# A change to a kernel

A Trainium2 kernel in Tile. Each change is traced through the code before it is run; then its result is given, and at the end why.

## The inputs

From the reference program:

~~~python
kernel_name = 'mk_hybrid_d1_jaxref_r8_484a71'
~~~

The reference program's inputs, by name, type and shape:

~~~text
L0_attn_a_x: float32 [4, 256, 512]
L0_attn_a_w_attn: float32 [1536, 512]
L0_attn_a_w_proj: float32 [512, 512]
L0_attn_a_adapter_wte: float32 [10, 512]
L0_attn_a_gating: float32 [1]
L0_attn_b_in_proj_w: float32 [18560, 512]
L0_attn_b_conv_w: float32 [10240, 1, 4]
L0_attn_b_conv_b: float32 [10240]
L0_attn_b_dt_bias: float32 [128]
L0_attn_b_A_log: float32 [128]
L0_attn_b_D: float32 [128]
L0_attn_b_norm_w: float32 [8192]
L0_attn_b_out_w: float32 [512, 8192]
L0_ffn_weight: float32 [512, 512]
L0_ffn_bias: float32 [512]
L0_ffn_centroids: float32 [64, 512]
L0_ffn_assignments: int32 [512]
~~~

## The kernel

This version passes the check below. Parts that the changes do not touch are left out, as marked.

~~~python
from contextlib import ExitStack
import numpy as np
import concourse.bass as bass
import concourse.tile as tile
from concourse import mybir
from concourse._compat import with_exitstack
F32 = mybir.dt.float32
F32R = mybir.dt.float32r
BF16 = mybir.dt.bfloat16
I32 = mybir.dt.int32
U32 = mybir.dt.uint32
AF = mybir.ActivationFunctionType
ALU = mybir.AluOpType
AX = mybir.AxisListType
PSUM = bass.MemoryType.PSUM
DRAM = bass.MemoryType.DRAM
P = 128
B, L, C = 4, 256, 512
NT = B * L
TT = NT // P
Q = 64
KC = C // P
NH, HD = 32, 16
NA = 10
H, PD, N, G = 128, 64, 128, 8
INTER = H * PD
NB = INTER // P
GB = NB // G
# ... lines 29 to 38 stand in the diff
NCOL = _at
NCOL_KEEP = COLS["ident"][1]
NCOL_ATTN = COLS["bdv"][1]
def constants():
    c = np.zeros((P, NCOL), np.float32)
    def put(name, v):
# ... lines 45 to 51 stand in the diff
        / np.float32(10000.0) ** (np.arange(0, HD, 2, dtype=np.float32) / np.float32(HD))
    ).astype(np.float32)
    angle = np.outer(np.arange(L, dtype=np.float32), theta).astype(np.float32)
    cos, sin = np.cos(angle), np.sin(angle)
    table = np.stack([np.concatenate([cos, cos], 1), np.concatenate([-sin, sin], 1)], 1)
    table = np.stack([table * np.float32(0.25), table], 1).astype(np.float32)
    put("rot", table.reshape(2, P, -1).transpose(1, 0, 2).reshape(P, -1))
    put("bdk", (r[:, None] // NA == np.arange(2)[None, :]).astype(np.float32))
    put("bdv", (np.arange(80)[:, None] // NA == r[None, :] // HD).astype(np.float32))
    put("idx", r[:, None].astype(np.float32))
    return c
@with_exitstack
def hybrid_kernel(
    ctx: ExitStack,
    tc: tile.TileContext,
    x_in, cst, wq, wk, wv, wte, wproj, gating,
    win, wdt, wout, nw, cw, cb, dskip, dtb, alog,
    ffw, ffb, asg, out,
):
    nc = tc.nc
    load = nc.sync.dma_start
# ... lines 73 to 76 left out
    ident = con.bitcast(F32)
# ... lines 78 to 83 left out
    def split(hl, v, engine=nc.vector):
        nc.scalar.copy(hl[0], v)
        engine.tensor_tensor(hl[1], v, hl[0].bitcast(F32), ALU.subtract)
    def mm3(o, ls, rs, first=True, last=True):
# ... lines 88 to 99 left out
    class Norm:
# ... lines 101 to 107 left out
        def root(self, a, b):
            r = self.rstd[:, a:b]
            ins = nc.scalar.activation(r, self.mv[:, a:b, 1], AF.Sqrt, bias=eps)
            nc.vector.reciprocal(r, r)
            return ins.ins
# ... lines 113 to 120 left out
        def scale(self, t, xn):
# ... lines 122 to 125 left out
        def turn(self, xn, tr, xs):
            for k in range(KC):
                nc.tensor.transpose(tr[:, k, :], xn[:, k * P : (k + 1) * P], ident)
            split(xs, tr)
        def turned(self, t, xn, tr, xs):
            self.scale(t, xn)
            self.turn(xn, tr, xs)
    class Feed:
        def __init__(self, name, w1, p2):
# ... lines 135 to 139 left out
            idx = t("i", [NCL, 1])
# ... lines 141 to 149 left out
        def weights(self, k, engine=nc.vector):
# ... lines 151 to 153 left out
        def tile(self, t, xs, halves):
            for j in range(2):
                self.products(xs, j, halves[j])
            self.chosen(t, halves)
# ... lines 158 to 160 left out
        def chosen(self, t, halves):
            p2 = self.p2
# ... lines 163 to 191 left out
    def attention(later):
        with ExitStack() as es:
            inner = ExitStack()
            pool = lambda name, bufs, **kw: es.enter_context(tc.tile_pool(name=name, bufs=bufs, **kw))
            w1 = pool("a_w", 1)
            p1 = pool("a1", 1)
            p2 = pool("a2", 2)
            p3 = pool("a3", 3)
            ps = pool("a_m", 3, space=PSUM)
# ... lines 201 to 204 left out
            rot = col("rot").rearrange("p (c f s d) -> p c f s d", c=2, f=2, s=2)
# ... lines 206 to 219 left out
            def normed(norm, t):
                xn = p1.tile([P, C], F32, name="axn", tag="axn")
                tr = ps.tile([P, KC, P], F32, name="tr", tag="m")
# ... lines 223 to 225 left out
            def projected(xs, w, where):
                pq = where[0].tile([P, C], F32, name="pq", tag=where[1])
                mm3(pq, [[v[:, k, :] for v in xs] for k in range(KC)],
                    [[v[:, k, :] for v in w] for k in range(KC)])
                return pq
# ... lines 231 to 264 left out
            AW = 8 * NA
# ... lines 266 to 361 left out
            def scores(b, u):
                qT, kT = turned_[b, u // 2]
                rs = state[b]["rs"]
                es_ = [p2.tile([P, 4, (c + 1) * P], F32, name=f"e{c}", tag=f"e{c}") for c in range(2)]
                made, tops = [], []
                for c in (1, 0):
                    n = (c + 1) * P
                    pair = [ps_s.tile([P, 2, n], F32, name="sc", tag="sc") for _ in range(2)]
                    for j in range(2):
                        blk = (u % 2) * 2 + j
                        for pr in range(2):
                            rows = slice(64 * pr, 64 * pr + 64)
                            nc.tensor.matmul(
                                pair[pr][:, j, :], qT[rows, blk, c * P : (c + 1) * P],
                                kT[rows, blk, :n], start=(j == 0), stop=False,
                            )
                    made += [(c, pr, sc) for pr, sc in enumerate(pair)]
                for c, pr, sc in made:
                    n = (c + 1) * P
                    nc.tensor.matmul(
                        sc[:, :, n - P :], identb, negb.unsqueeze(1).to_broadcast([P, 2, P]),
                        start=False, stop=True,
                    )
                    nm = p3.tile([P, 2], F32, name="nmx", tag="nmx", bufs=4)
                    nc.vector.tensor_reduce(nm, sc, AX.X, ALU.max, negate=True)
                    tops.append(nm)
                yield
                for (c, pr, sc), nm in zip(made, tops):
                    for j in range(2):
                        h = 4 * u + 2 * j + pr
                        nc.scalar.activation(
                            es_[c][:, 2 * j + pr, :], sc[:, j, :], AF.Exp,
                            bias=nm[:, j : j + 1], accum_out=rs[:, c, h : h + 1],
                        )
                all_es[8 * b + u] = es_
                yield
            def turn(es_):
                e0, e1 = (
                    p2.tile([P, 4, (2 - c) * P], F32, name=f"eT{c}", tag=f"eT{c}") for c in range(2)
                )
                for src, k, dst in (
                    (es_[0], 0, e0[:, :, :P]), (es_[1], 0, e0[:, :, P:]), (es_[1], 1, e1)
                ):
                    pt = ps.tile([P, 4, P], F32, name="ptr", tag="m")
                    for j in range(4):
                        nc.tensor.transpose(pt[:, j, :], src[:, j, k * P : (k + 1) * P], ident)
                    nc.scalar.copy(dst, pt) if src is es_[0] else nc.vector.tensor_copy(dst, pt)
                return e0, e1
            def weigh(b, u, eT):
                v = vs[b % 2]
                py = ps_y.tile([P, L], F32, name="py", tag="py")
                for j in range(4):
                    h = 4 * u + j
                    nc.tensor.matmul(
                        py[32 * j : 32 * j + 32, :], v[:, 0, h * HD : h * HD + 32], eT[0][:, j, :],
                        start=True, stop=False,
                    )
                for j in range(4):
                    h = 4 * u + j
                    nc.tensor.matmul(
                        py[32 * j : 32 * j + 32, P:], v[:, 1, h * HD : h * HD + 32], eT[1][:, j, :],
                        start=False, stop=True,
                    )
                ys = p2.tile([P, L], F32, name="ys")
                nc.vector.tensor_copy(ys, py)
                return ys
# ... lines 428 to 473 left out
            def closed(b, ks):
# ... lines 475 to 479 left out
                for k in ks:
                    y = st["y"][:, :, k * P : (k + 1) * P]
                    tr = ps.tile([P, L], F32, name="try2", tag="m")
# ... lines 483 to 490 left out
            def projected_out(b, c):
                po = ps.tile([P, C], F32, name="po", tag="m")
                cs = slice(c * P, (c + 1) * P)
# ... lines 494 to 496 left out
            def finished(b, c, po):
                t = 2 * b + c
                ins = nc.vector.tensor_tensor(x[:, t, :], x[:, t, :], po, ALU.add)
# ... lines 500 to 513 left out
            cs = p2.tile([P, NH, HD], F32, name="cs", tag="t1").rearrange("p h d -> p (h d)")
# ... lines 515 to 534 left out
            nc.gpsimd.tensor_copy(negb, col("neg"))
# ... lines 536 to 559 left out
            first = prepared(0)
# ... lines 561 to 573 left out
            with tc.manual_schedule(engines={nc.tensor.engine}):
                for i in range(n):
# ... lines 576 to 581 left out
                    scoring = scores(b, u)
# ... lines 583 to 619 left out
                    if i == 23:
                        inner.close()
                        feed = Feed("f", *(
                            later.enter_context(
                                tc.tile_pool(name=f"f{v}", bufs=v, side="right", reuse_waits="tile")
# ... lines 625 to 651 left out
                pos = [projected_out(b, c) for c in range(2)]
# ... lines 653 to 658 left out
                def turned_late(t):
                    tr = ps.tile([P, KC, P], F32, name="tr", tag="m")
# ... lines 661 to 665 left out
                halves = {t: [ps_s.tile([P, FH], F32, name="pd", tag="sc") for _ in range(2)] for t in xns}
# ... lines 667 to 673 left out
    def mixer(feed, later):
        with ExitStack() as es, ExitStack() as inner:
            pool = lambda name, bufs, **kw: es.enter_context(tc.tile_pool(name=name, bufs=bufs, **kw))
            inside = lambda name, bufs, **kw: inner.enter_context(tc.tile_pool(name=name, bufs=bufs, **kw))
            freed = {"reuse_waits": "tile"}
            w0 = pool("m0", 1, **freed)
            nw_s = w0.tile([P, NB], F32, name="nw_s")
            rg_s = [w0.tile([P, TT], F32, name=f"rg{i}") for i in range(2)]
            po_ = pool("mo", 2, **freed)
            ps = pool("m_m", 2, space=PSUM, **freed)
            w1 = inside("m1", 1, **freed)
            pw = inside("mw", 3, **freed)
            es_y, es_p = ExitStack(), ExitStack()
            ps_y = es_y.enter_context(tc.tile_pool(name="m_y", bufs=1, space=PSUM, side="right", **freed))
            ps_p = es_p.enter_context(tc.tile_pool(name="m_p", bufs=2, space=PSUM, **freed))
            NW = win.shape[0]
            raws, pieces = {}, {}
            xs = [w1.tile([P, KC, NT], F32R, name=f"mx{i}") for i in range(2)]
            def fetch(i):
                if i < NW and i not in raws:
                    raws[i] = pw.tile([P, KC, P], F32, name="wr", tag="wr", bufs=3)
                    load(raws[i], win[i])
            def prepare(i):
                for n in range(i, i + 3):
# ... lines 698 to 704 stand in the diff
            wdt_s = pw.tile([P, KC, P], F32, name="wdt_s", tag="wr", bufs=3)
# ... lines 706 to 713 stand in the diff
            prepare(1)
            cw_s = w1.tile([P, NB + 2 * G, 4], F32, name="cw_s")
            load(cw_s, cw)
# ... lines 717 to 723 stand in the diff
            feed.select(
                ps.tile([NCL, P], F32, name="cnt", tag="m"),
                ps_y.tile([P, B * L], F32, name="msk", tag="pyy")[:, :C],
            )
            first = [ps_p.tile([P, NT], F32, name="pp", tag="pp") for _ in range(2)]
            xns = {}
            def normalised(p):
                quarter = lambda j, n: project((wd, pieces[0])[j], first[j], slice(n * L, (n + 1) * L))
                if p > 0:
                    quarter(0, p - 1)
                if p < B:
                    for t in (2 * p, 2 * p + 1):
                        tr = ps.tile([P, KC, P], F32, name="tr", tag="m")
                        mnorm.turn(xns.pop(t), tr, [v[:, :, t * P : (t + 1) * P] for v in xs])
                if p > 0:
                    quarter(1, p - 1)
            for p in range(B):
                pin = {"pin": tc.keep_in_program_order} if p else {}
                ts = (2 * p, 2 * p + 1)
                if p == 0:
                    pin = {"pin": tc.keep_in_program_order}
# ... lines 745 to 747 left out
                    for t in ts:
# ... lines 749 to 752 left out
                        warmed(ps.tile([P, C], F32, name="warm", tag="m"), [x[:, t, :]])
                else:
                    for t in ts:
                        feed.take(t, **pin)
                    for t in ts:
                        mnorm.stats(t, **pin)
                    mnorm.root(2 * p, 2 * p + 2)
                    mnorm.shift(2 * p, 2 * p + 2)
                if p:
                    normalised(p - 1)
                for t in ts:
                    xns[t] = po_.tile([P, C], F32, name="mxn", tag="wo0", bufs=GB)
                    mnorm.scale_there(t, xns[t])
            normalised(B - 1)
            normalised(B)
            later.close()
            p2 = inside("m2", 2, **freed)
            cumd = dram.tile([H, NT], F32, name="cumd")
            col_t = w1.tile([P, H, TT], F32, name="col_t")
# ... lines 772 to 778 stand in the diff
            dtile = lambda n, j: [
                po_.tile([P, 512], F32, name=f"{n}{i}", tag=f"wo{j}", bufs=GB) for i in range(2)
            ]
            vs, es2, lgs, ss = dtile("dv", 0), dtile("de", 0), dtile("dl", 1), dtile("dsr", 1)
            for v, e, h in zip(vs, es2, hs):
                nc.scalar.activation(v, pp[:, h], AF.Identity, bias=dtb_s)
                nc.vector.scalar_tensor_tensor(e, v, -1.0, v, ALU.mult, ALU.min)
            for e in es2:
                nc.scalar.activation(e, e, AF.Exp)
            for e, lg in zip(es2, lgs):
                nc.scalar.activation(lg, e, AF.Ln, bias=ones[:, 0:1])
            for s, e in zip(ss, es2):
                nc.vector.tensor_scalar(s, e, 1.0 / 3.0, -0.5, ALU.mult, ALU.add)
                nc.vector.tensor_tensor(s, s, e, ALU.mult)
                nc.vector.scalar_tensor_tensor(s, s, 1.0, e, ALU.add, ALU.mult)
            pair = lambda v: v.rearrange("p (k u i) -> p k u i", u=2, i=Q)
            das, natural = dtile("dda", 1), dtile("dc", 0)
            dts, cums = (p2.tile([P, NT], F32, name=n, tag="x2", bufs=2) for n in ("ddt", "dcum"))
            suf = po_.tile([P, 512], F32, name="dsuf", tag="wo1", bufs=GB)
            for u, (s, e, lg, v, da, nat, h) in enumerate(zip(ss, es2, lgs, vs, das, natural, hs)):
# ... lines 799 to 801 left out
                apart = lambda t: t.rearrange("p (k i) -> p k i", i=Q)
# ... lines 803 to 813 left out
            for j in range(2):
                qs = slice(j * 4, j * 4 + 4)
                tr = ps.tile([P, 4, P], F32, name="trd", tag="m")
                for c in range(4):
                    nc.tensor.transpose(tr[:, c, :], cums[:, (4 * j + c) * P : (4 * j + c + 1) * P], ident)
                nc.scalar.copy(col_t[:, :, qs].rearrange("p h c -> p c h"), tr)
                tr = ps.tile([P, 2, P], F32, name="trs", tag="m")
                for c in range(2):
                    nc.tensor.transpose(tr[:, c, :], suf[:, (2 * j + c) * P : (2 * j + c + 1) * P], ident)
                nc.scalar.copy(end_t[:, :, j * 2 : j * 2 + 2].rearrange("p h c -> p c h"), tr)
                tr = ps.tile([P, 4, P], F32, name="trd", tag="m")
                for c in range(4):
                    nc.tensor.transpose(tr[:, c, :], dts[:, (4 * j + c) * P : (4 * j + c + 1) * P], ident)
                nc.scalar.activation(dt_t[:, qs, :], tr, AF.Relu)
            def piece(v, j, c, k=0, n=None):
                at, step = 4 * c + j * 7 + k * (1 + 2 * j), 1 + 2 * j
                n = 4 - c - k if n is None else n
                return v[:, at : at + (n - 1) * step + 1 : step, :]
            def pieces_of(v, at, step, n, pair):
# ... lines 833 to 843 stand in the diff
                )
                av = acc.rearrange("p (b t) -> p b t", b=B)
                pv = pp.rearrange("p (b t) -> p b t", b=B)
                for tap in range(3):
                    d = 3 - tap
                    nc.vector.scalar_tensor_tensor(
# ... lines 850 to 870 stand in the diff
                                o = (2 * u + j) * L + c * Q
                                nc.tensor.matmul(
# ... lines 873 to 934 stand in the diff
                    for c in range(4):
                        for u in range(2):
                            us = slice(u * Q, (u + 1) * Q)
                            for hh in range(2):
                                d = slice(hh * PD, (hh + 1) * PD)
                                nc.tensor.matmul(
                                    py[d, u, j * L + c * Q : (j + 1) * L].rearrange("p (k i) -> p k i", i=Q),
                                    xd[us, 4 * j + c, d], piece(es2[hh], j, c)[us],
# ... lines 943 to 999 stand in the diff
                mm3(po, [[v[:, k % 4, :] for v in hl] for k in ks], [wos[g][k] for k in ks],
                    half == 0, half == 1)
            def scaled(g, t, po):
                nc.vector.scalar_tensor_tensor(
                    x[:, t, :], po, rgs[g][:, t : t + 1], x[:, t, :], ALU.mult, ALU.add
                )
# ... lines 1006 to 1099 stand in the diff
            f1, f2 = pool("f1", 1, **freed), pool("f2", 2, **freed)
            feed = Feed("g", f1, f2)
            for k in range(KC):
                feed.weights(k)
            ov = out.rearrange("(t p) c -> p t c", p=P)
            turned_ = {}
            def fed(t):
                where = (ps_o, "po") if t == TT - 1 else (ps_d, "pd")
                feed.tile(
                    t, turned_.pop(t), [where[0].tile([P, FH], F32, name="pd", tag=where[1]) for _ in range(2)]
# ... lines 1110 to 1116 stand in the diff
                feed.norm.stats(t)
                rooted = feed.norm.root(t, t + 1)
                with tc.issue_after(rooted) if t == TT - 1 else ExitStack():
                    for n in range(*{TT - 2: (0, 0), TT - 1: (t - 2, t)}.get(t, (max(0, t - 1), t))):
                        fed(n)
                xn = f2.tile([P, C], F32, name="gxn", tag="gxn")
                tr = ps.tile([P, KC, P], F32, name="tr", tag="m")
                turned_[t] = [f2.tile([P, KC, P], F32R, name=f"gxs{j}", tag=f"gxs{j}", bufs=3) for j in range(2)]
                feed.norm.turned(t, xn, tr, turned_[t])
            primed(AF.Exp)
            fed(TT - 1)
            feed.select(ps.tile([NCL, P], F32, name="cnt", tag="m"), ps.tile([P, C], F32, name="msk", tag="m"))
            for t in range(TT):
                feed.take(t)
                load(ov[:, t, :], x[:, t, :])
    later = ExitStack()
    mixer(attention(later), later)
def arrange(inputs):
    f = {k[3:]: np.asarray(v) for k, v in inputs.items()}
    def turned(w):
        return np.ascontiguousarray(w.T.reshape(-1, P, w.shape[0]).transpose(1, 0, 2))
    wa = f["attn_a_w_attn"]
    wte = np.tile(f["attn_a_adapter_wte"], (8, 1))
    wi = f["attn_b_in_proj_w"]
    order = [2 * NB, 2 * NB + G]
# ... lines 1142 to 1151 stand in the diff
    cw = f["attn_b_conv_w"].reshape(-1, P, 4).transpose(1, 0, 2)
    a = {
        "x": f["attn_a_x"].reshape(NT, C),
        "cst": constants(),
        "wq": turned(wa[:C]),
        "wk": turned(wa[C : 2 * C]),
        "wv": turned(wa[2 * C :]),
        "wte": turned(wte),
        "wproj": turned(f["attn_a_w_proj"]),
        "gating": f["attn_a_gating"].reshape(1, 1),
        "win": win,
        "wdt": turned(wi[(2 * NB + 2 * G) * P :]),
        "wout": wo,
        "nw": f["attn_b_norm_w"].reshape(NB, P).T,
        "cw": cw,
        "cb": f["attn_b_conv_b"].reshape(-1, P).T,
        "dskip": np.repeat(f["attn_b_D"], PD).reshape(NB, P).T,
        "dtb": f["attn_b_dt_bias"].reshape(H, 1),
        "alog": f["attn_b_A_log"].reshape(H, 1),
        "ffw": turned(np.concatenate([f["ffn_centroids"], f["ffn_weight"]])).reshape(P, KC, 2, FH),
# ... lines 1172 to 1175 left out
def kernel(**inputs):
# ... lines 1177 to 1180 left out
    for name, a in arrange(inputs).items():
        arrays[f"in_{name}_dram"] = a
        args.append(
            nc.dram_tensor(
# ... lines 1185 to 1187 left out
    args.append(nc.dram_tensor("out_0_dram", (NT, C), F32, kind="ExternalOutput").ap())
# ... lines 1189 to 1192 left out
~~~

## The check

Each version is built for the chip and then run in the instruction-level simulator with its race detector on. The run must end, and the outputs must be finite and agree with the reference within bounds. A version can fail by a data race, a semaphore race, a deadlock, NaN or inf, wrong values, a read of memory that it has not written, or a refusal by the build. The simulator fills memory that was never written with NaN and refuses most reads of bytes that still belong to an earlier tile. Tile gives a tile its slot at its first write; tiles of one tag take their slots in the order in which the code first writes them, while other ready work may be reordered; a deadlock over slots is found when the kernel is built. The race detector takes semaphore waits and drains, with what follows from them, as order. Queue order serves between TensorE's matmuls and transposes, except in the row-tile case below; on another engine it does not order a compute instruction's write after an earlier compute instruction's read, whatever the distance. It also counts as data races, when nothing orders them, two engines on one PSUM bank and 32-partition quadrant, reads included; two matmuls from different row tiles of one tiling mode into one bank and quadrant; and two Pool instructions in which different Q7 cores both read or both write the same 16 partitions, the cores being counted from each operand's start partition. A wait on an engine's compute instruction covers its earlier compute instructions. Most reads of SBUF or PSUM bytes last written under another tensor's name are refused, padding included.

## Change 1, to the kernel above

~~~diff
--- before.py
+++ after.py
@@ -29,10 +29,11 @@
 NCL = 64
 FH = (NCL + C) // 2
 EPS = 1e-5
+NEXT = {3: "b", 4: "c"}
 COLS = {}
 _at = 0
 for _name, _w in (
-    ("ident", 128), ("neg", 128), ("rot", 128), ("bdk", 2), ("bdv", 128), ("idx", 1), ("past", 64),
+    ("ident", 128), ("neg", 128), ("rot", 128), ("bdk", 2), ("bdv", 128), ("idx", 1), ("tri", 256),
 ):
     COLS[_name] = (_at, _at + _w)
     _at += _w
@@ -45,7 +46,7 @@
         c[: v.shape[0], COLS[name][0] : COLS[name][1]] = v
     r = np.arange(P)
     put("ident", np.eye(P, dtype=np.float32))
-    put("past", np.where(np.arange(Q)[None, :] < r[:, None] % Q, -3e38, 0.0).astype(np.float32))
+    put("tri", (np.arange(L)[None, :] >= r[:, None] % Q).astype(np.float32))
     put("neg", np.where(r[None, :] > r[:, None], -1e30, 0.0).astype(np.float32))
     theta = (
         np.float32(1.0)
@@ -698,7 +699,17 @@
                     fetch(n)
                 if i < NW and i not in pieces:
                     pieces[i] = [pw.tile([P, KC, P], F32R, name=f"w{j}", tag=f"w{j}") for j in range(2)]
-                    split(pieces[i], raws.pop(i), nc.gpsimd if i < 5 else nc.vector)
+                    split(pieces[i], raws.pop(i), nc.gpsimd)
+            def upper_piece(i):
+                if i >= NW:
+                    return lambda: None
+                w = pieces[i] = [pw.tile([P, KC, P], F32R, name=f"w{j}", tag=f"w{j}") for j in range(2)]
+                r = raws.pop(i)
+                nc.scalar.copy(w[0], r)
+                def lower():
+                    nc.vector.tensor_tensor(w[1], r, w[0].bitcast(F32), ALU.subtract)
+                    fetch(i + 3)
+                return lower
             def project(w, pp, cols):
                 mm3(pp[:, cols], [[v[:, k, :] for v in w] for k in range(KC)],
                     [[v[:, k, cols] for v in xs] for k in range(KC)])
@@ -706,8 +717,8 @@
             load(wdt_s, wdt)
             wd = [pw.tile([P, KC, P], F32R, name=f"wd{i}", tag=f"w{i}") for i in range(2)]
             split(wd, wdt_s, nc.gpsimd)
-            past = w1.tile([P, Q], F32, name="past")
-            load(past, cst[:, COLS["past"][0] : COLS["past"][1]])
+            tri = w1.tile([P, L], F32, name="tri")
+            load(tri, cst[:, COLS["tri"][0] : COLS["tri"][1]])
             dtb_s = w1.tile([P, 1], F32, name="dtb_s")
             load(dtb_s, dtb)
             prepare(0)
@@ -717,7 +728,7 @@
             cb_s = w1.tile([P, NB + 2 * G], F32, name="cb_s")
             load(cb_s, cb)
             load(nw_s, nw)
-            nc.gpsimd.memset(w1.tile([P, 360], F32, name="fill1"), 0.0)
+            nc.gpsimd.memset(w1.tile([P, 168], F32, name="fill1"), 0.0)
             dh = w1.tile([P, NB], F32, name="dh")
             load(dh, dskip)
             mnorm = Norm("m")
@@ -772,7 +783,7 @@
             end_t = w1.tile([P, H, 4], F32, name="end_t")
             dt_t = w1.tile([P, TT, H], F32, name="dt_t")
             pp = first[0]
-            reset = p2.tile([P, NT], F32, name="reset", tag="sq")[:, :512]
+            reset = p2.tile([P, NT], F32, name="reset", tag="sq", bufs=1)[:, :512]
             nc.gpsimd.memset(reset, 1.0)
             nc.gpsimd.memset(reset.rearrange("p (c i) -> p c i", i=P)[:, :, 0:1], 0.0)
             hs = [slice(half * 512, half * 512 + 512) for half in range(2)]
@@ -833,11 +844,10 @@
                 r = v[:, at : at + (n - 1) * step + 1 : step, :]
                 part, *rest = [list(d) for d in r.ap]
                 return bass.AP(r.tensor, r.offset, [part, [pair * Q, 2], *rest])
-            silus = []
             def conv(pp, ch, inner):
                 acc = (
                     p2.tile([P, NT], F32, name="acc", tag="acc", bufs=1) if inner
-                    else po_.tile([P, NT], F32, name="bc", tag="gb", bufs=3)
+                    else po_.tile([P, NT], F32, name="bc", tag="gb", bufs=4)
                 )
                 nc.scalar.activation(
                     acc, pp, AF.Identity, bias=cb_s[:, ch : ch + 1], scale=cw_s[:, ch, 3:4]
@@ -850,21 +860,23 @@
                         av[:, :, d:], pv[:, :, : L - d], cw_s[:, ch, tap : tap + 1], av[:, :, d:],
                         ALU.mult, ALU.add,
                     )
-                if not inner:
-                    silus.append(nc.scalar.activation(acc, acc, AF.Silu).ins)
-                    return acc
+                return acc
+            def silu(acc):
+                nc.scalar.activation(acc, acc, AF.Silu)
+            def side_by_side(acc):
                 x2 = p2.tile([P, NT], F32, name="x2", tag="x2", bufs=2)
-                silus.append(nc.scalar.activation(
+                nc.scalar.activation(
                     pair(x2).rearrange("p k u i -> p u k i"),
                     acc.rearrange("p (u k i) -> p u k i", u=2, i=Q), AF.Silu,
-                ).ins)
+                )
                 return x2
             def scores(bt, ct):
                 gm = p2.tile([P, 20, Q], F32, name="gm", tag="gm")
+                yield gm
                 for j in range(2):
                     for cs in ((0, 1), (2, 3)):
                         pg = ps.tile([P, 512], F32, name="pg", tag="m")
-                        at = 0
+                        at, made = 0, []
                         for c in cs:
                             n = (4 - c) * Q
                             for u in range(2):
@@ -873,62 +885,65 @@
                                     pg[u * Q : (u + 1) * Q, at : at + n], bt[:, o : o + Q],
                                     ct[:, o : o + n], start=True, stop=True,
                                 )
+                            made.append((c, at, n))
                             at += n
-                        at = 0
-                        for c in cs:
-                            n = (4 - c) * Q
-                            nc.vector.tensor_copy(
-                                piece(gm, j, c), pg[:, at : at + n].rearrange("p (k i) -> p k i", i=Q)
+                        apart = lambda v: v.rearrange("p (k i) -> p k i", i=Q)
+                        for c, at, n in made:
+                            nc.vector.tensor_tensor(
+                                piece(gm, j, c), apart(pg[:, at : at + n]), apart(tri[:, :n]), ALU.mult
                             )
-                            at += n
-                return gm
+                        yield
             def rows(h):
-                r = p2.tile([P, 2 * L], F32, name="r", tag="r", bufs=4)
+                r = p2.tile([P, 2 * L], F32, name="r", tag="r", bufs=2)
                 for u in range(2):
                     load(
                         r[u * Q : (u + 1) * Q, :],
                         cumd[h : h + 1, u * 2 * L : (u + 1) * 2 * L].to_broadcast([Q, 2 * L]),
                     )
                 return r
-            def differences(h, r):
+            def own_and_next(e):
+                return pieces_of(e, 0, 4, 4, 7), pieces_of(e, 1, 8, 2, 9)
+            def differences(h):
                 e = p2.tile([P, 20, Q], F32, name="em", tag="em", bufs=3)
-                own, next_ = pieces_of(e, 0, 4, 4, 7), pieces_of(e, 1, 8, 2, 9)
-                rv = r.rearrange("p (j c i) -> p j c i", j=2, c=4)
+                own, next_ = own_and_next(e)
+                rv = rr[h].rearrange("p (j c i) -> p j c i", j=2, c=4)
                 cv = col_t[:, h, :].rearrange("p (j c) -> p j c", j=2).unsqueeze(3)
                 nc.vector.tensor_tensor(own, rv, cv.to_broadcast([P, 2, 4, Q]), ALU.subtract)
-                nc.gpsimd.tensor_tensor(
-                    own, own, past.unsqueeze(1).unsqueeze(1).to_broadcast([P, 2, 4, Q]), ALU.add
-                )
                 nc.vector.tensor_tensor(
                     next_, rv[:, :, 1::2, :], cv[:, :, 0::2].to_broadcast([P, 2, 2, Q]), ALU.subtract
                 )
+                return e
+            def exponentials(h, e):
+                r = rr.pop(h)
+                rv = r.rearrange("p (j c i) -> p j c i", j=2, c=4)
                 for j in range(2):
                     for c in range(2):
                         nc.scalar.activation(
                             piece(e, j, c, 2 - c, 2), rv[:, j, 2:, :], AF.Exp,
                             bias=end_t[:, h, 2 * j + c : 2 * j + c + 1],
                         )
+                own, next_ = own_and_next(e)
                 nc.scalar.activation(next_, next_, AF.Exp)
-                nc.scalar.activation(own, own, AF.Exp)
-                return e
+                nc.scalar.activation(own, own, AF.Relu, scale=-1.0)
+                nc.scalar.activation(own, own, AF.Exp, scale=-1.0)
+                if h + 2 < H:
+                    rr[h + 2] = rows(h + 2)
             def weighted(e, gm):
                 nc.vector.tensor_tensor(e, e, gm, ALU.mult)
             def turned(n, x2):
                 xd = p2.tile([P, TT, P], F32, name="xd", tag="xd", bufs=1)
-                for half in range(2):
-                    yield xd
+                trs = [ps.tile([P, 4, P], F32, name="trx", tag="m") for _ in range(2)]
+                for c in range(TT):
+                    nc.tensor.transpose(trs[c // 4][:, c % 4, :], x2[:, c * P : (c + 1) * P], ident)
+                for half, tr in enumerate(trs):
                     hs = slice(half * 4, half * 4 + 4)
-                    tr = ps.tile([P, 4, P], F32, name="trx", tag="m")
-                    for q in range(4):
-                        c = half * 4 + q
-                        nc.tensor.transpose(tr[:, q, :], x2[:, c * P : (c + 1) * P], ident)
                     nc.vector.tensor_tensor(
                         xd[:, hs, :].rearrange("p c (h d) -> p c h d", h=2),
                         tr.rearrange("p c (h d) -> p c h d", h=2),
                         dt_t[:, hs, 2 * n : 2 * n + 2].unsqueeze(3).to_broadcast([P, 4, 2, PD]),
                         ALU.mult,
                     )
-                yield
+                return xd
             def product(xd, es2):
                 py = ps_y.tile([P, 2, 2 * L], F32, name="pyy", tag="pyy")
                 for j in range(2):
@@ -943,57 +958,82 @@
                                     start=(c == 0), stop=(c == 3),
                                 )
                 return py
-            def gated(n, x2, gt, py, sq):
-                gb = po_.tile([P, NT], F32, name="gb", tag="gb", bufs=3)
+            def gated(n, x2, gt, py):
+                gb = po_.tile([P, NT], F32, name="gb", tag="gb", bufs=4)
                 for u, h in enumerate(hs):
                     k = lambda v: v.rearrange("p (k i) -> p k i", i=Q)
                     nc.vector.scalar_tensor_tensor(
                         k(gb[:, h]), pair(x2)[:, :, u], dh[:, n : n + 1], k(py[:, u]), ALU.mult, ALU.add
                     )
                 nc.vector.tensor_tensor(gb, gb, gt, ALU.mult)
+                return gb
+            def spilled(n, gb):
                 if n < NB - 1:
-                    load(spill[(n // GB) % 2][n % GB], gb)
+                    nc.scalar.dma_start(spill[(n // GB) % 2][n % GB], gb)
                 else:
                     last.append(gb)
-                if sq is None:
-                    sq = p2.tile([P, NT], F32, name="sq", tag="sq")
-                    nc.scalar.activation(sq, gb, AF.Square)
+            def squared(n, x2, gb):
+                g = n // GB
+                if g not in sqs:
+                    sqs[g] = p2.tile([P, NT], F32, name="sq", tag="sq", bufs=1)
+                    nc.scalar.activation(sqs[g], gb, AF.Square)
                 else:
                     nc.scalar.activation(x2, gb, AF.Square)
-                    (nc.gpsimd if n < NB - 1 else nc.vector).tensor_tensor(sq, sq, x2, ALU.add)
-                return sq
+                    (nc.gpsimd if n < NB - 1 else nc.vector).tensor_tensor(sqs[g], sqs[g], x2, ALU.add)
             last = []
             spill = [dram.tile([GB, P, NT], F32, name=f"spill{i}") for i in range(2)]
-            def out_weights(g, k):
-                r = po_.tile([P, C], F32, name="wor", tag="wor", bufs=2)
-                tc.keep_in_program_order(load(r, wout[g * GB + k]))
-                n = g * GB + k
+            wraws = {}
+            def fetch_out(n):
+                if n < NB:
+                    wraws[n] = po_.tile([P, C], F32, name="wor", tag="wor", bufs=4)
+                    load(wraws[n], wout[n])
+            def upper_out(n):
+                r = wraws.pop(n)
                 w = [po_.tile([P, C], F32R, name=f"wo{j}", tag=f"wo{j}", bufs=GB) for j in range(2)]
+                wos.setdefault(n // GB, []).append(w)
                 nc.scalar.activation(w[0], r, AF.Copy, scale=nw_s[:, n : n + 1])
-                nc.vector.scalar_tensor_tensor(
-                    w[1], r, nw_s[:, n : n + 1], w[0].bitcast(F32), ALU.mult, ALU.subtract
-                )
-                return w
-            def root(sq):
+                def lower():
+                    nc.vector.scalar_tensor_tensor(
+                        w[1], r, nw_s[:, n : n + 1], w[0].bitcast(F32), ALU.mult, ALU.subtract
+                    )
+                    if n % GB < 4:
+                        fetch_out(n + 4)
+                return lower
+            def sums(g):
+                sq = sqs.pop(g)
                 pq = ps.tile([P, TT], F32, name="pqs", tag="m")
                 for t in range(TT):
                     nc.tensor.matmul(
                         pq[:, t : t + 1], sq[:, t * P : (t + 1) * P], ones[:, 0:1], start=True, stop=True
                     )
+                return pq
+            def root(pq):
                 rg = rg_s.pop(0)
                 rg_s.append(rg)
                 nc.scalar.activation(rg, pq, AF.Sqrt, bias=eps, scale=1.0 / (GB * P))
-                nc.vector.reciprocal(rg, rg)
                 return rg
             def recall(g, t, half):
                 r = po_.tile([P, 4, P], F32, name="gr", tag="gr", bufs=2)
+                n = 3 if half == 1 and g == G - 1 else 4
+                load(
+                    r[:, :n, :],
+                    spill[g % 2][half * 4 : half * 4 + n, :, t * P : (t + 1) * P].rearrange("k p t -> p k t"),
+                )
+                return r
+            def upper_recalled(r, g, t, half):
                 s = [po_.tile([P, 4, P], F32R, name=f"gh{j}", tag=f"gh{j}", bufs=3) for j in range(2)]
-                ts = slice(t * P, (t + 1) * P)
                 n = 3 if half == 1 and g == G - 1 else 4
-                load(r[:, :n, :], spill[g % 2][half * 4 : half * 4 + n, :, ts].rearrange("k p t -> p k t"))
-                split([v[:, :n, :] for v in s], r[:, :n, :])
+                nc.scalar.copy(s[0][:, :n, :], r[:, :n, :])
                 if n < 4:
-                    split([v[:, n, :] for v in s], last[0][:, ts])
+                    split([v[:, n, :] for v in s], last[0][:, t * P : (t + 1) * P])
+                def lower():
+                    nc.vector.tensor_tensor(
+                        s[1][:, :n, :], r[:, :n, :], s[0][:, :n, :].bitcast(F32), ALU.subtract
+                    )
+                return s, lower
+            def parts(g, t, half):
+                s, lower = upper_recalled(recall(g, t, half), g, t, half)
+                lower()
                 return s
             def partial(po, g, hl, half):
                 ks = range(half * 4, half * 4 + 4)
@@ -1006,94 +1046,183 @@
             order = [("b", 0), ("c", 0)]
             for n in range(NB):
                 order += [("x", n), ("g", n)]
-                if n % GB == 6 and n // GB + 1 < G:
-                    order.append(("b", n // GB + 1))
-                if n % GB == 7 and n // GB + 1 < G:
-                    order.append(("c", n // GB + 1))
+                if n % GB in NEXT and n // GB + 1 < G:
+                    order.append((NEXT[n % GB], n // GB + 1))
             at = {v: i for i, v in enumerate(order)}
             def projected(kind, n):
-                i = at[kind, n]
-                prepare(i + 1)
-                prepare(i + 2)
-                w = pieces.pop(i)
-                if i == 0:
-                    return first[1]
+                w = pieces.pop(at[kind, n])
                 pp = (
                     ps_y.tile([P, NT], F32, name="pp", tag="pyy") if (kind, n) == ("g", 0)
                     else ps_p.tile([P, NT], F32, name="pp", tag="pp")
                 )
                 for half in range(2):
+                    yield pp
                     project(w, pp, slice(half * 512, half * 512 + 512))
+                yield pp
+            def whole(steps):
+                for pp in steps:
+                    pass
                 return pp
-            bt = conv(projected("b", 0), NB, False)
-            ct = conv(projected("c", 0), NB + G, False)
-            gms = {0: scores(bt, ct)}
-            rr = {h: rows(h) for h in range(4)}
-            stage, sqs, wos, rgs, todo = {}, {}, {}, {}, []
-            recalled = []
-            PER = {1: 2, 2: 1, 3: 1, 4: 1, 5: 1, 6: 1, 7: 1}
-            for i in range(NB + 1):
+            sqs, wos, rgs, gms, group, rr = {}, {}, {}, {}, {}, {}
+            prepare(1)
+            prepare(2)
+            group["b"] = conv(first[1], NB, False)
+            pieces.pop(0)
+            prepare(3)
+            fetch(6)
+            group["c"] = conv(whole(projected("c", 0)), NB + G, False)
+            for kind in "bc":
+                silu(group[kind])
+            scoring = scores(group["b"], group["c"])
+            gms[0] = next(scoring)
+            for _ in scoring:
+                pass
+            rr.update((h, rows(h)) for h in range(2))
+            halves, parted = {}, {}
+            def fetch_half(q, s):
+                halves[q, s] = recall(q, s // 2, s % 2)
+            def upper_half(q, s):
+                parted[q, s], lower = upper_recalled(halves.pop((q, s)), q, s // 2, s % 2)
+                def lower_and_fetch():
+                    lower()
+                    if 1 <= s <= 13:
+                        fetch_half(q, s + 2)
+                    elif s == 14 and q + 1 < G - 1:
+                        fetch_half(q + 1, 0)
+                return lower_and_fetch
+            def outer(q, t):
+                po = ps.tile([P, C], F32, name="pog", tag="m")
+                for half in range(2):
+                    partial(po, q, parted.pop((q, 2 * t + half)), half)
+                return q, t, po
+            xs2, gts, ems, xds, gbs = {}, {}, {}, {}, {}
+            late_ = []
+            def decays(i):
+                for h, e in zip((2 * i, 2 * i + 1), ems[i]):
+                    exponentials(h, e)
+            def turn(i):
+                xds[i] = turned(i, xs2[i])
+            def weigh(i):
+                for e in ems[i]:
+                    weighted(e, gms[i // GB])
+            def inner_products(i):
+                py = product(xds.pop(i), ems.pop(i))
+                gbs[i] = gated(i, xs2[i], gts.pop(i), py)
+            def block(i):
                 g, gi = divmod(i, GB)
-                if i < NB:
-                    x2 = conv(projected("x", i), i, True)
-                if 1 <= i <= NB:
-                    m = i - 1
-                    px2, gt, xd, em = stage.pop(m)
-                    py = product(xd, em)
-                    sq = sqs.get(m // GB)
-                    sqs[m // GB] = gated(m, px2, gt, py, sq)
-                if i < NB:
-                    pp = projected("g", i)
-                    gt = p2.tile([P, NT], F32, name="gt", tag="gt", bufs=1)
-                    nc.scalar.activation(gt, pp, AF.Silu)
-                    em = []
-                    for h in (2 * i, 2 * i + 1):
-                        with tc.issue_after(silus[2]) if i == 0 else ExitStack():
-                            em.append(differences(h, rr.pop(h)))
-                        if h + 4 < H:
-                            rr[h + 4] = rows(h + 4)
-                if gi == 0 and i >= GB:
-                    todo = [(g - 1, t) for t in range(TT)]
-                if gi == 1 and i >= GB:
-                    rgs[g - 1] = root(sqs.pop(g - 1))
-                if i < NB:
-                    turning = turned(i, x2)
-                    xd = next(turning)
-                    next(turning)
-                for _ in range(PER.get(gi, 0)):
-                    if recalled:
-                        q, t, hl = recalled.pop(0)
-                        po = ps.tile([P, C], F32, name="pog", tag="m")
-                        for half in range(2):
-                            partial(po, q, hl[half], half)
-                        scaled(q, t, po)
-                if i < NB:
-                    for _ in turning:
+                n = at["x", i]
+                lower = []
+                def lowered():
+                    for f in lower:
+                        f()
+                    lower.clear()
+                out = (g - 1, gi - 1) if gi else (g - 2, TT - 1)
+                if out[0] < 0:
+                    out = None
+                first_out = gi == 1
+                if i >= 2:
+                    spilled(i - 2, gbs[i - 2])
+                if g and gi == 1:
+                    fetch_half(g - 1, 1)
+                    fetch_half(g - 1, 2)
+                if late_:
+                    nc.vector.reciprocal(rgs[g - 1], rgs[g - 1])
+                    scaled(*late_.pop())
+                if g and gi == 2:
+                    upper_half(g - 1, 3)()
+                x_steps = projected("x", i)
+                next(x_steps)
+                next(x_steps)
+                if i:
+                    decays(i - 1)
+                waiting = [k for k in "bc" if k + "pp" in group]
+                for k in waiting:
+                    group[k] = conv(group.pop(k + "pp"), (NB if k == "b" else NB + G) + g + 1, False)
+                if i:
+                    turn(i - 1)
+                    weigh(i - 1)
+                acc = conv(next(x_steps), i, True)
+                if i >= 2:
+                    squared(i - 2, xs2.pop(i - 2), gbs.pop(i - 2))
+                done = outer(*out) if out and not first_out else None
+                lower.append(upper_piece(n + 2))
+                if g and gi >= 1:
+                    ss = {1: (1,), 2: (4, 5)}.get(gi, (2 * gi, 2 * gi + 1))
+                    lower.extend(upper_half(g - 1, s) for s in ss)
+                if g and gi == 1:
+                    lower.extend(upper_out((g - 1) * GB + k) for k in range(4, 8))
+                xs2[i] = side_by_side(acc)
+                for k in waiting:
+                    silu(group[k])
+                if done:
+                    scaled(*done)
+                lowered()
+                g_steps = projected("g", i)
+                next(g_steps)
+                if not done:
+                    next(g_steps)
+                if i:
+                    inner_products(i - 1)
+                if done:
+                    next(g_steps)
+                scoring = None
+                if gi == 6 and g + 1 < G:
+                    scoring = scores(group.pop("b"), group.pop("c"))
+                    gms[g + 1] = next(scoring)
+                    next(scoring)
+                    next(scoring)
+                pp = next(g_steps)
+                lower.append(upper_piece(n + 3))
+                if g and gi == 0:
+                    lower.append(upper_half(g - 1, 0))
+                    lower.extend(upper_out((g - 1) * GB + k) for k in range(4))
+                if g and gi == 1:
+                    lower.append(upper_half(g - 1, 2))
+                ems[i] = [differences(h) for h in (2 * i, 2 * i + 1)]
+                lowered()
+                if scoring:
+                    for _ in scoring:
                         pass
-                    if gi == 6 and g + 1 < G:
-                        bt = conv(projected("b", g + 1), NB + g + 1, False)
-                    if gi == 7 and g + 1 < G:
-                        ct = conv(projected("c", g + 1), NB + G + g + 1, False)
-                        gms[g + 1] = scores(bt, ct)
-                    for e in em:
-                        weighted(e, gms[g])
-                    stage[i] = (x2, gt, xd, em)
-                for _ in range(PER.get(gi + 1, 0) if i < NB else 0):
-                    if todo:
-                        q, t = todo.pop(0)
-                        recalled.append((q, t, [recall(q, t, half) for half in range(2)]))
-                if gi >= 6 and g < G:
-                    ks = {6: (0, 1, 2, 3), 7: (4, 5, 6, 7)}[gi]
-                    wos.setdefault(g, []).extend(out_weights(g, k) for k in ks)
+                if gi == 6:
+                    for k in range(4):
+                        fetch_out(g * GB + k)
+                if g == 0 and gi == 7:
+                    fetch_half(0, 0)
+                gts[i] = p2.tile([P, NT], F32, name="gt", tag="gt", bufs=1)
+                nc.scalar.activation(gts[i], pp, AF.Silu)
+                if g and first_out:
+                    rgs[g - 1] = root(sums(g - 1))
+                    late_.append(outer(*out))
+                if gi in NEXT and g + 1 < G:
+                    group[NEXT[gi] + "pp"] = whole(projected(NEXT[gi], g + 1))
+                    upper_piece(n + 4)()
+            with tc.manual_schedule(
+                engines={e.engine for e in (nc.tensor, nc.scalar, nc.vector, nc.gpsimd)}
+            ):
+                for i in range(NB):
+                    block(i)
+            i = NB - 1
+            spilled(i - 1, gbs[i - 1])
+            decays(i)
+            turn(i)
+            weigh(i)
+            squared(i - 1, xs2.pop(i - 1), gbs.pop(i - 1))
+            scaled(*outer(G - 2, TT - 1))
+            inner_products(i)
+            spilled(i, gbs[i])
+            squared(i, xs2.pop(i), gbs.pop(i))
+            for k in range(GB):
+                upper_out((G - 1) * GB + k)()
             es_p.close()
             ps_o = pool("m_o", 4, space=PSUM, **freed)
             pos = {}
             def begun(t):
                 pos[t] = ps_o.tile([P, C], F32, name="pog", tag="po")
-                partial(pos[t], G - 1, recall(G - 1, t, 0), 0)
+                partial(pos[t], G - 1, parts(G - 1, t, 0), 0)
             for t in range(4):
                 begun(t)
-            rgs[G - 1] = root(sqs.pop(G - 1))
+            rgs[G - 1] = root(sums(G - 1))
+            nc.vector.reciprocal(rgs[G - 1], rgs[G - 1])
             es_y.close()
             inner.close()
             ps_d = pool("f_d", 2, space=PSUM, side="right", **freed)
@@ -1110,7 +1239,7 @@
                 )
             for t in range(TT):
                 po = pos.pop(t)
-                partial(po, G - 1, recall(G - 1, t, 1), 1)
+                partial(po, G - 1, parts(G - 1, t, 1), 1)
                 scaled(G - 1, t, po)
                 if t + 4 < TT:
                     begun(t + 4)
@@ -1142,10 +1271,8 @@
     for n in range(NB):
         order += [NB + n, n]
         g, gi = divmod(n, GB)
-        if g + 1 < G and gi == 6:
-            order.append(2 * NB + g + 1)
-        if g + 1 < G and gi == 7:
-            order.append(2 * NB + G + g + 1)
+        if g + 1 < G and gi in NEXT:
+            order.append(2 * NB + (0 if NEXT[gi] == "b" else G) + g + 1)
     blocks = wi[: (2 * NB + 2 * G) * P].reshape(-1, P, KC, P)[order]
     win = np.ascontiguousarray(blocks.transpose(0, 3, 2, 1))
     wo = f["attn_b_out_w"].T.reshape(NB, P, C)
~~~

### Trace

1. Hunks in order.
- Constants: "past" (64 columns) becomes "tri" (256 columns, 1 where column >= row % 64); `NEXT = {3: "b", 4: "c"}`.
- `prepare`: every split on gpsimd. New `upper_piece`: tags w0, w1 and wr (3 slots each).
- `tri` [P, 256] replaces `past` [P, 64]; fill1 goes from 360 to 168.
- Tag sq goes to bufs 1, gb to 4, r to 2, wor to 4.
- `conv` loses its Silu. `scores` becomes a generator and multiplies by `tri`.
- `differences` and `exponentials` are split; the gpsimd add is removed.
- `turned` takes two "m" PSUM tiles together.
- `gated`, `spilled` (DMA on the scalar queue) and `squared` are split, likewise `fetch_out`/`upper_out`, `sums`/`root` and `recall`/`upper_recalled`.
- New `block(i)` under `manual_schedule` on four engines, plus a tail.
- `arrange` follows NEXT.

2. Space, per partition. w1: tri +768 B, fill1 -768 B. gb +4096, wor +4096, r -4096 (2 x 2048), sq -4096. Net 0. po_ grows by 8 KiB and outlives `inner.close()`, which frees w1, pw and p2; that total cannot be formed from the printed lines.

3. Weight order. Kernel and `arrange` both put b(g+1) after gi 3 and c(g+1) after gi 4. Indices: b0=0, c0=1, x0=2, g0=3. `prepare(1)`, `(2)`, `(3)` make pieces 1 to 3 and fetch up to 5; `fetch(6)` follows. Block 0 (n=2) makes pieces 4 and 5, fetching 7 and 8. Block 3 (n=8): x3=8, g3=9, b1=10, x4=11; it makes 10, 11, then `upper_piece(n + 4)` makes 12 = g4. Block 4 (n=11): makes 13=c1, 14=x5, 15=g5. Block 5 (n=14) makes 16, 17. Every pop finds its key.

4. Slots wr and w. `fetch(6)` is a fourth raw (4, 5, 6 pending, after 3). It takes the slot of raw 3, released by the split in `prepare(3)`. For w: block 0 makes piece 4 after x0 (2) is projected, with 3 live, and piece 5 after g0 is projected. In block 3, piece 12 is made after `whole(projected(...))` has read 10, so 11 and 12 are live. At most three live at once.

5. Masking. `own` holds cum_i - cum_j. `Relu, scale=-1.0` then `Exp, scale=-1.0` gives exp(min(d, 0)), in (0, 1], so no overflow meets a zero of `tri`. `tri[:, :n]` masks only its first 64 columns, because a column >= 64 exceeds row % 64. That is the k=0 chunk, the diagonal. Kept set: i >= p % 64, the same as the old `past`. The multiply has one PSUM input, pg, which the Trainium skill, PSUM — Partial Sum Buffer, allows for VectorE.

6. Slots r (2) and em (3). `rows(h + 2)` is issued after `exponentials(h)`; r(h) has then been read by `differences` in the block before. In block i, `decays(i - 1)` loads 2i and 2i+1 before `differences` pops nothing and reads `rr[h]`. For em, `differences` of block i follows `inner_products(i - 1)`, so both earlier tiles have their last reader ahead in program order.

7. ps_p ("pp", 2 slots). Block 3: x3, g3, then b1 takes x3's slot (read by conv). Block 4: x4 takes g3's slot (Silu done); `waiting` runs conv on b1; g4 takes b1's slot; c1 takes x4's. Block 5 is the same. g0 sits in "pyy" and its Silu ends block 0, before `product(0)` in block 1.

8. x2 (2 slots) and acc. `side_by_side(acc)` for i needs x2(i-2), whose last use `squared(i - 2, ...)` stands earlier in the block. `gts[i]` (1 slot) follows `inner_products(i - 1)`.

9. gb (4 slots). Block 4: gb2 live at entry, b1 written, gb2 released, gb3 made. Block 5: gb3, b1, c1, then gb3 released, gb4. Block 6: b1, c1, gb4, gb5; scores frees b1 and c1. Peak 3 to 4; fits.

10. sq (1 slot). Group 0 gets n=7 in block 9; `sums(0)` reads it at the end of block 9; n=8 opens the next tile in block 10. In order. `reset` is read only in lines before the loop. Tail: 62, 63, then `sums(G - 1)`.

11. Spill reads. spill[0][7] is stored at the start of block 9, just before `fetch_half(0, 1)` reads blocks 4 to 7. `fetch_half(0, 0)` in block 7 reads 0 to 3, stored by block 5. `fetch_half(q + 1, 0)` at s=14, block 8(q+1)+7, needs blocks up to 8(q+1)+3. Overwrite of spill[q % 2] begins at block 8(q+2)+2; the last read, s=15, is fetched in block 8(q+1)+6. The scalar-queue DMA is a tracked access on a dram tile, ordered by Tile's waits.

12. gr (2 slots). g=1: half 0 consumed in block 8. Block 9 fetches 1, 2 and consumes both; their lowers fetch 3, 4. Block 10 consumes 3 (fetch 5), then 4, 5 (fetch 6, 7). Block 15 consumes 14, 15. The ScalarE copies of both s precede the vector lowers, and both raws are resident by then.

13. gh (3 slots). Block 9: parted 0, 1, 2; outer(t=0) at block end reads 0, 1. Block 10: 3 is made, `outer(0, 1)` reads 2, 3, then 4, 5. Block 16: `outer(0, 7)` reads 14, 15, then (1, 0) is made. For q=6, s=14: `q + 1 < G - 1` is false, and the tail uses `parts`.

14. wo0/wo1 (8 slots). Block 8g: `upper_out` k=0..3 of group g-1 comes after `outer(g - 2, 7)`, the last reader of the old eight. k=4..7 in block 8g+1 precede the first outer at its end. wor: fetched at gi 6, refetched in the lowers. Tail: `scaled(*outer(G - 2, TT - 1))` precedes `upper_out` of group 7.

15. "m" PSUM (2 slots). `turned` writes both trs, then vector reads them. Block gi=1 ends with pq (read by Sqrt) and po in `late_`; `scaled` opens block gi=2, before `turn`. In a `done` block po takes the slot of trs[0]; `scaled(*done)` precedes scoring's pg. Each pg is read before the second after it is written.

16. rg (2 tiles). rgs[g-1] is written at the end of block 8g+1; the tile's last user, group g-3, finished in block 8(g-1). The reciprocal stands before `scaled(*late_.pop())`. In the tail rgs[7] reuses the tile of group 5. gm (2 slots): gms[g+1] is written in block 8g+6, after gms[g-1] was last read in block 8g.

17. Weighing. Every slot request has its releasing reader earlier in program order, so pinning four engines to that order forms no cycle; the sync queue's loads wait on readers and stores placed ahead of them. Lines 73 to 76 and 1189 to 1192 are left out. The riskiest new access is `fetch_half(g - 1, 1)` reading a spill block stored a moment before on another queue; `spilled(i - 2, gbs[i - 2])` standing ahead of it gives the tracked dependency. The forecast is a pass.

Verdict before the run: it passes the check (chance of passing: 66 in 100).

### Result

The version passed the check. It also gave the right result on a Trainium2 chip.

## Why change 1 passed

A near version produced NaN or inf:

~~~text
NonfiniteError: dt.float32@em_5224_set:[[1280, 128], [448, 2], [256, 4], [1, 64]]_acted has 32256 nonfinite elements, 49.21875%
~~~

From that version to this one:

~~~diff
--- before.py
+++ after.py
@@ -925,10 +925,10 @@
                 own, next_ = own_and_next(e)
                 nc.scalar.activation(next_, next_, AF.Exp)
-                nc.scalar.activation(own, own, AF.Exp)
+                nc.scalar.activation(own, own, AF.Relu, scale=-1.0)
+                nc.scalar.activation(own, own, AF.Exp, scale=-1.0)
                 if h + 2 < H:
                     rr[h + 2] = rows(h + 2)
             def weighted(e, gm):
-                flat = lambda v: v.rearrange("p k i -> p (k i)")
-                nc.vector.scalar_tensor_tensor(flat(e), flat(e), 3e38, flat(gm), ALU.min, ALU.mult)
+                nc.vector.tensor_tensor(e, e, gm, ALU.mult)
             def turned(n, x2):
                 xd = p2.tile([P, TT, P], F32, name="xd", tag="xd", bufs=1)
~~~

The weak place is the diagonal chunk `own`. The change removes the gpsimd add of `past` (-3e38) that stood before `nc.scalar.activation(own, own, AF.Exp)` in the earlier kernel, and moves the mask into `gm` through `tri`. Masked entries now reach ScalarE as raw differences. `AF.Relu, scale=-1.0` followed by `AF.Exp, scale=-1.0` gives exp(min(d, 0)), never above 1, and the zeros of `tri` remove those entries in `weighted`.

The near version ran plain `Exp` on `own` and clamped later with `3e38, ... ALU.min`. The message's pattern is `pieces_of(e, 0, 4, 4, 7)`: 448 = 7 x 64, 256 = 4 x 64, and 128 x 2 x 4 x 64 = 65536 elements. Columns below row % 64 number 2016 per 64 x 64 block; 2 partition halves x 8 chunks x 2016 = 32256, the reported count. So likely every masked entry overflowed.

The rule comes from the message: a non-finite activation result stops the run where it is produced, before a later clamp acts. By the code, the clamp times zero would have given 0; no chip run of that version is shown. The present version's chip result stands on its own run.

The trace in hindsight. Step 5 decided it: it saw that the Relu and Exp pair caps the value before the mask. One phrase there is false: "in (0, 1]"; in fp32 a very negative difference underflows to 0, so the range is [0, 1], which is harmless. Its "cum_i - cum_j" rested partly on left-out lines that fill `cumd`. Step 17 ranked the spill read as riskiest; the near version's run points to the unmasked exponential. The indices and slot counts of steps 3 to 16 recount correctly. Step 3 passes over one detail: piece 1 comes from the earlier `prepare(1)`, and the second `prepare(1)` makes no piece but loads raw 1 again, because `raws.pop(i)` had removed its key; that raw is never read, so it is harmless. The build settles the space total that step 2 left open, and the absence of a slot cycle.

To carry over. When a mask moves from an additive term before `Exp` to a multiply after it, check that the argument of `Exp` is bounded on the masked entries; a clamp after the activation leaves inf in the intermediate tile.
